# Spectral mixing block with depthwise convolution, then frequency-domain patch attention

A Trainium2 kernel in raw Bass, and a series of changes to it. Each change is traced through the code, then its result is given.

The kernel runs two residual blocks on four 64 by 64 images with 16 channels, each engine having its own hand-written instruction stream. The first block normalises, mixes in the Fourier domain on PE, transforms back through `ht` and `yy`, and applies a depthwise and projection stage whose result is `x2`. `channel_major` then transposes the normalised `x2` into PSUM, the DVE evacuates it into `tr`, and SP stores it to `padded` and `parts` in DRAM and reloads it as shifted taps in `ui` and `ui9`. A pipelined loop of 43 steps gathers tiles, forms query, key and value products, works on 8 by 8 patches and adds the result to `x2`. Semaphore counts order all engines and DMAs, and the eight PSUM banks and the `arena` buffer are reused across the stages.

## The inputs

The reference program's inputs, by name, type and shape:

~~~text
x: float32 [4, 64, 64, 16]
L0_conv_g1: float32 [16]
L0_conv_b1: float32 [16]
L0_conv_g2: float32 [16]
L0_conv_b2: float32 [16]
L0_conv_w_te: float32 [16, 32]
L0_conv_b_te: float32 [32]
L0_conv_w_fc: float32 [64, 64]
L0_conv_b_fc: float32 [64]
L0_conv_w_tp: float32 [32, 16]
L0_conv_b_tp: float32 [16]
L0_conv_w_fe: float32 [16, 32]
L0_conv_b_fe: float32 [32]
L0_conv_w_dw: float32 [3, 3, 1, 32]
L0_conv_b_dw: float32 [32]
L0_conv_w_fp: float32 [32, 16]
L0_conv_b_fp: float32 [16]
L1_conv_w_hidden: float32 [16, 192]
L1_conv_w_qkv: float32 [3, 3, 192, 192]
L1_conv_w_out: float32 [64, 16]
L1_conv_ln1_scale: float32 [16]
L1_conv_ln1_bias: float32 [16]
L1_conv_ln2_scale: float32 [64]
L1_conv_ln2_bias: float32 [64]
~~~

## The kernel

This version passes the check below. Parts that the changes do not touch are left out, as marked.

~~~python
from contextlib import ExitStack
import numpy as np
import concourse.bass as bass
from concourse import mybir
F32, BF16 = mybir.dt.float32, mybir.dt.bfloat16
ACT = mybir.ActivationFunctionType
ALU = mybir.AluOpType
AX = mybir.AxisListType
P = 128
NB, S, C = 4, 64, 16
G2 = NB // 2
H0 = 32
U = S // 2 + 1
S2 = S + 2
HID = 192
CH = HID // 3
SL, NC = 32, 30
TAPS = 9
SLOTS = 8 + 2
FULL = P // C
UV = U * S
EPS0, EPS1 = 1e-3, 1e-6
NX = 4
NW = S // NX
WJ = NX + 2
KW = WJ * C + WJ
WARM = 7
FPN = 96
def columns(*sizes):
    at, place = 0, {}
    for name, n in sizes:
        place[name] = (at, at + n)
        at += n
    return place, at
FIRST, NFIRST = columns(("f1c", 2 * U), ("f1s", 2 * U), ("mask", 2 * NB), ("sign", 1))
MORE, NMORE = columns(("dre", S), ("dim", S), ("selre", S), ("selim", S), ("ev", 2 * S), ("e2re", P), ("e2im", P), ("ident", P),
                      ("dq", P), ("inv", P), ("mean", 2 * C))
TAPC, NTAPC = columns(("rep", KW), ("onessel", KW), ("one1", KW))
SPLIT = [(d, w) for w in range(3) for d in range(3) if (d, w) != (2, 2)]
VECS = "b_te b1 g1 b_fc g2 b2 b_dw ln2_scale ln2_bias ln1_scale ln1_bias".split()
WTS, NWTS = columns(("teT", NB * C), ("te", H0), ("fc", 4 * H0), ("fc2", 4 * H0), ("vecs", len(VECS)), ("tp", 2 * C), ("fe", H0),
                    ("bfe", H0), ("dw", 3 * NX * H0), ("wfp", FPN), ("wo", 2 * C), ("b_tp", C), ("b_fp", C), ("hid", 2 * H0))
def constants():
    first, more, taps = np.zeros((P, NFIRST)), np.zeros((P, NMORE)), np.zeros((C, NTAPC))
    def put(name, a):
        for place, k in ((FIRST, first), (MORE, more), (TAPC, taps)):
            if name in place:
                lo, hi = place[name]
                k[:a.shape[0], lo:hi] = a.reshape(a.shape[0], hi - lo)
# ... lines 50 to 95 left out
    def tile(m):
        t = np.zeros((8, 2, 8, 2, 64))
        for q in range(2):
            t[:, q, :, q, :] = m.reshape(64, 8, 8).transpose(2, 1, 0)
        return t.reshape(P, P)
# ... lines 101 to 103 left out
    put("rep", np.concatenate([np.tile(np.eye(C), (1, WJ)), np.zeros((C, WJ))], 1))
    put("onessel", np.concatenate([np.zeros((C, WJ * C)), np.ones((C, WJ))], 1))
    put("one1", np.concatenate([np.zeros((1, WJ * C)), np.ones((1, WJ))], 1))
    ones = np.zeros((WJ, NW, NB, S2))
    for j in range(WJ):
        for t in range(NW):
# ... lines 110 to 112 left out
def laid_out(i):
    w = np.zeros((P, NWTS), np.float32)
    def put(name, a, row=0, at=0):
        lo = WTS[name][0] + at
        w[row:row + a.shape[0], lo:lo + a.shape[1]] = a
    for b in range(NB):
        put("teT", i["L0_conv_w_te"].T, at=C * b)
    put("te", i["L0_conv_w_te"])
    for r in range(2):
        put("fc", i["L0_conv_w_fc"][H0 * r:H0 * r + H0], at=2 * H0 * r)
        put("fc2", i["L0_conv_w_fc"][0:H0], at=2 * H0 * r)
    copies = {"g1": 8, "b_fc": 2, "b_dw": 4, "ln2_scale": 2, "ln2_bias": 2, "ln1_scale": 8, "ln1_bias": 8}
    for n, v in enumerate(VECS):
        a = i[("L1_conv_" if v.startswith("ln") else "L0_conv_") + v]
        put("vecs", np.tile(a, copies.get(v, 1))[:, None], at=n)
    for q in range(4):
# ... lines 129 to 133 left out
    put("bfe", i["L0_conv_b_fe"][None])
    for dy in range(3):
        for xx in range(NX):
            for dx in range(3):
                j = xx + dx
                for row, n in ((j * C, C), (WJ * C + j, 1)):
                    put("dw", np.broadcast_to(i["L0_conv_w_dw"][dy, dx], (n, H0)), row, H0 * (NX * dy + xx))
    put("b_tp", np.broadcast_to(i["L0_conv_b_tp"], (P, C)))
    put("b_fp", np.broadcast_to(i["L0_conv_b_fp"], (P, C)))
    for q in range(2):
        put("hid", i["L1_conv_w_hidden"][:, 96 * q:96 * q + 96].T, at=H0 * q)
    wq = i["L1_conv_w_qkv"].transpose(2, 1, 0, 3).reshape(2, HID // 2, TAPS * HID).transpose(1, 0, 2)
    return w, np.ascontiguousarray(wq)
def two_blocks(nc, x, weights, wqkv, first, more, taps, ones_rows, out):
    with ExitStack() as ctx:
        def sb(name, shape, dtype=F32):
            return ctx.enter_context(nc.sbuf_tensor(name, shape, dtype))
        def sem(name):
            return ctx.enter_context(nc.semaphore(name))
        bank = [ctx.enter_context(nc.psum_tensor(f"bank{i}", [P, 512], F32)) for i in range(8)]
        padded = nc.dram_tensor("padded", (C, NB, SLOTS, 8 * S2), F32, kind="Internal").ap()
        parts = nc.dram_tensor("parts", (3, C, NB, 8, 8 * S2), BF16, kind="Internal").ap()
        kf, km, kt, wt = sb("kf", [P, NFIRST]), sb("km", [P, NMORE]), sb("kt", [C, NTAPC]), sb("wt", [P, NWTS])
        def const(name, rows=P):
            for place, k in ((FIRST, kf), (MORE, km), (TAPC, kt), (WTS, wt)):
                if name in place:
                    lo, hi = place[name]
                    return k[0:min(rows, k.shape[0]), lo:hi]
        def vec(name, rows=P):
            n = WTS["vecs"][0] + VECS.index(name)
            return wt[0:rows, n:n + 1]
        xt = sb("xt", [P, G2, S, C])
        x1 = sb("x1", [P, G2, S, C])
        x2 = sb("x2", [P, G2, S, C])
        xc = sb("xc", [P, G2, S, C])
        sq = sb("sq", [P, G2, S, C])
        zp = sb("zp", [P, G2, S2, C])
        st = sb("st", [P, G2, 4, S])
        spec = sb("spec", [P, 2 * UV])
        f1 = spec[:, 0:UV].rearrange("p (u b c) -> p u b c", u=U, b=NB)
        hc = spec[:, UV:2 * UV]
        tr = sb("tr", [P, G2, 2, 10, S2])
        UW = S * S2
        arena = sb("arena", [P, 4 * UW])
        sp = arena[:, 0:UV]
        gl = arena[:, 2176:2176 + 4096].rearrange("p (i b n) -> p i b n", i=2, b=NB)
        ht = arena[:, 6272:6272 + 4096].rearrange("p (u n) -> p u n", u=S)
        yy = arena[:, 10368:10368 + 4096].rearrange("p (j q r x) -> p j q r x", j=8, q=4, r=2)
        uw = arena[:, 0:NW * NB * S2].rearrange("p (t b y) -> p t b y", t=NW, b=NB)
        gd = arena[:, 4224:4224 + NW * NB * S].rearrange("p (t b y) -> p t b y", t=NW, b=NB)
        ui = arena[:, :].rearrange("p (i z n) -> p i z n", i=2, z=2)[:, :, 0, :].rearrange("p i (x t y) -> p i x t y", x=8, t=8)
        ui9 = arena[:, 3 * UW:4 * UW].bitcast(BF16).rearrange("p (i x t y) -> p i x t y", i=2, x=8, t=8)
        smix = sb("smix", [P, 2 * NB])
        wmix1 = sb("wmix1", [P, NB, 2, 2 * H0])
        hb = sb("hb", [H0, 2])
        wmix2 = sb("wmix2", [P, 2 * C])
# ... lines 190 to 197 left out
        wc9 = sb("wc9", [P, HID], BF16)
        tr9 = sb("tr9", [P, 2, 3, 10, S2], BF16)
        wo1 = sb("wo1", [P, 2 * C])
        wo2 = sb("wo2", [P, 2 * C])
# ... lines 202 to 231 left out
        st9_dma = [sem(f"st9_dma{b}") for b in range(NB)]
        part_act, part_dve = sem("part_act"), sem("part_dve")
        im_first, im_ld = sem("im_first"), [sem("im_ld0"), sem("im_ld1")]
        tiled, qk_mm, qk_ev, v_mm, v_ev = sem("tiled"), sem("qk_mm"), sem("qk_ev"), sem("v_mm"), sem("v_ev")
        f_mm, k_ev, prod, comb, p_mm, p_ev, o_mm, o_ev, osq, vo_done = map(
            sem, "f_mm k_ev prod comb p_mm p_ev o_mm o_ev osq vo_done".split())
# ... lines 238 to 241 left out
        def spans(n):
            return slice(512 * n, min(512 * n + 512, UV))
        def f1_bank(j):
            return bank[(0, 1, 2, 3, 4, 0, 1, 2)[j]]
        def f1_evac(copy, j):
            g, c4 = divmod(j, 4)
            src = f1_bank(j)[:, 0:4 * 2 * U].rearrange("p (c b u) -> p c b u", c=4, b=2)
            return copy(f1[:, :, 2 * g:2 * g + 2, 4 * c4:4 * c4 + 4].rearrange("p u b c -> p c b u"), src)
        def w_evac(copy, j):
            g, t4 = divmod(j, 4)
            src = bank[t4][0:WJ * C, :].rearrange("p (t b y) -> p t b y", t=4, b=2)
            return copy(uw[0:WJ * C, 4 * t4:4 * t4 + 4, 2 * g:2 * g + 2, 1:S + 1], src)
        def xs(h):
            return slice(S // 2 * h, S // 2 * (h + 1))
        def half_no(k, g, h):
            return 2 * (G2 * k + g) + h + 1
        def part_of(i):
            return tr9[:, :, i, 1:9, 1:S + 1]
        def left_of(g):
            return xc[:, g].rearrange("p x c -> p (x c)").rearrange("p (b t y) -> p b t y", b=2, t=8)
        def x1_bank(j):
            return bank[(4, 5, 2, 3)[j]]
        def unit_banks(u):
            return (bank[6], bank[7]) if u < 7 else (bank[0], bank[1])
        def token_bank(u, i):
            return bank[6 + i] if u < 7 else bank[3 + i]
        def gd_of(j):
            g, t4 = divmod(j, 4)
            return gd[:, 4 * t4:4 * t4 + 4, 2 * g:2 * g + 2, :]
        @block.sync
        def _(sp_):
            xin = x.rearrange("(g b) y x c -> g (b y) x c", g=G2)
            sp_.dma_start(xt[:, 0], xin[0]).then_inc(ld_x0, 16)
            sp_.dma_start(xt[:, 1], xin[1]).then_inc(ld_x1, 16)
            sp_.dma_start(km[:, :], more).then_inc(ld_more, 16)
            sp_.dma_start(wq[:, :, :, :].rearrange("p q t n -> p q (t n)"), wqkv).then_inc(ld_q, 16)
            sp_.wait_ge(wfold_ready, 1)
            for t in range(FULL):
                j, e = divmod(t, 2)
                sp_.dma_start(wc[C * t:C * t + C, :], wfold[32 * j:32 * j + C, HID * e:HID * e + HID]).then_inc(wc_ld, 16)
            sp_.wait_ge(w9_split, 1)
            for r, (_, part) in enumerate(SPLIT):
                sp_.dma_start(wc9[C * r:C * r + C, :], w9s[:, part, :]).then_inc(wc_ld, 16)
            sp_.wait_ge(m2_mm, 5)
            sp_.dma_start(uw[WJ * C:KW, :, :, :].rearrange("p t b y -> p (t b y)"), ones_rows).then_inc(ld_ones, 16)
            for b in range(NB):
                g, b2 = divmod(b, 2)
                if b2 == 0:
                    sp_.wait_ge(tr_ev, 2 * (g + 1))
                    for s in range(SLOTS):
                        lane, t0 = (s - 1) % 8, 1 + (s - 1) // 8
                        src = tr[C * lane:C * lane + C, g].rearrange("p b t y -> p b (t y)")[:, :, S2 * t0:S2 * (t0 + 8)]
                        sp_.dma_start(padded[:, 2 * g:2 * g + 2, s, :], src).then_inc(st_dma[g], 16)
                sp_.wait_ge(part_dve, 2 * g + 2)
                for s in range(2, SLOTS):
                    lane, t0 = (s - 1) % 8, 1 + (s - 1) // 8
                    src = tr9[C * lane:C * lane + C, b2].rearrange("p i t y -> p i (t y)")[:, :, S2 * t0:S2 * (t0 + 8)]
                    sp_.dma_start(parts[:, :, b, s - 2].rearrange("i c n -> c i n"), src).then_inc(st9_dma[b], 16)
                if b >= 2:
                    sp_.wait_ge(tiled, 8 * (b - 1))
                sp_.wait_ge(st_dma[g], 16 * SLOTS)
                if b == 1:
                    sp_.wait_ge(fp_mm, 8)
                for t0, t1, done in ((0, 4, im_first), (4, 8, im_ld[0])) if b == 0 else ((0, 8, im_ld[b % 2]),):
                    at, w = S2 * t0, S2 * (t1 - t0) - 2
                    for t in range(FULL):
                        dx, dy = divmod(t, 3)
                        dst = ui[C * t:C * t + C, 1 - b % 2].rearrange("p x t y -> p x (t y)")
                        sp_.dma_start(dst[:, :, at:at + w], padded[:, b, dx:dx + 8, dy + at:dy + at + w]).then_inc(done, 16)
                    sp_.wait_ge(st9_dma[b], 16 * 8)
                    rows = parts[:, :, b].rearrange("i c x n -> (i c) x n")
                    for row, n in ((0, 3 * C), (3 * C, 3 * C), (6 * C, 2 * C)):
                        dst = ui9[row:row + n, 1 - b % 2].rearrange("p x t y -> p x (t y)")
                        sp_.dma_start(dst[:, :, at:at + w], rows[0:n, :, 2 + at:2 + at + w]).then_inc(done, 16)
            ov = out.rearrange("(g b) y x c -> g (b y) x c", g=G2)
            for u in range(8):
                g, q = divmod(u, 4)
                sp_.wait_ge(out_add, u + 1)
                sp_.dma_start(ov[g, 32 * q:32 * q + 32], ot[32 * q:32 * q + 32, g]).then_inc(out_st, 16)
            sp_.wait_ge(out_st, 16 * 8)
        @block.gpsimd
        def _(pool):
            pool.memset(eps[:, 0:1], EPS0).then_inc(ready0, 1)
            pool.memset(eps[:, 1:2], EPS1).then_inc(ready0, 1)
            pool.memset(ht[:, U:S, :], 0.0).then_inc(ready0, 1)
            pool.memset(zp[:, :, 0:S2:S2 - 1, :], 0.0).then_inc(zp_zero, 1)
            pool.wait_ge(ld_first, 16)
            pool.wait_ge(ld_w, 16)
            pool.tensor_scalar(smix[:, :], const("mask"), vec("g1"), None, ALU.mult).then_inc(smix_done, 1)
            pool.memset(tr[:, :, :, :, :], 0.0).then_inc(tr_zero, 1)
            pool.memset(tr9[:, :, :, :, :], 0.0).then_inc(zero9, 1)
            def per_channel(name):
                return const(name).rearrange("p (a c) -> p a c", a=1).broadcast_to([P, S // 2, C])
            pool_links = [0]
            def pool_link(ins_):
                ins_.then_inc(pool_chain, 1)
                pool_links[0] += 1
                pool.wait_ge(pool_chain, pool_links[0])
            def split(left, a, part, signal):
                pool_link(pool.tensor_copy(part[0], a))
                pool_link(pool.tensor_tensor(left, a, part[0], ALU.subtract))
                pool_link(pool.tensor_copy(part[1], left))
                pool.tensor_tensor(part[2], left, part[1], ALU.subtract).then_inc(signal, 1)
            pool.wait_ge(w9_ready, 1)
            split(w9[:, 1, :], w9[:, 0, :], [w9s[:, i, :] for i in range(3)], w9_split)
# ... lines 347 to 350 left out
            pool.wait_ge(m2_mm, 5)
            pool.memset(uw[0:WJ * C, :, :, 0:S2:S2 - 1], 0.0).then_inc(uw_zero, 1)
            for g in range(G2):
                for h in range(2):
                    pool.wait_ge(centred, half_no(1, g, h))
                    pool.tensor_tensor(x1[:, g, xs(h)], x1[:, g, xs(h)], per_channel("b_fp"), ALU.add).then_inc(x1b_done, 1)
            def times_v(m):
                u, k = divmod(m, 4)
                pool.wait_ge(o_ev, m + 1)
                if u >= 2:
                    pool.wait_ge(r_mm, u - 1)
                pool.tensor_tensor(vo[:, u % 2, k, :], vs[:, u % 2, k, :], os_[:, u % 2, k, :], ALU.mult).then_inc(vo_done, 1)
# ... lines 363 to 373 left out
        def _(act):
# ... lines 375 to 377 left out
            tables = []
            def load_table(func):
                act.activation(eps[:, 2 + len(tables):3 + len(tables)], eps[:, 0:1], func)
                tables.append(func)
            def square(k, g, halves=(0, 1)):
                for h in halves:
                    act.wait_ge(centred, half_no(k, g, h))
                    act.activation(sq[:, g, xs(h)], xc[:, g, xs(h)], ACT.Square).then_inc(squared, 1)
            def deviation(k, g, halves=(0, 1)):
                for h in halves:
                    act.wait_ge(var_sum, half_no(k, g, h))
                    act.activation(st[:, g, 2, xs(h)], st[:, g, 1, xs(h)], ACT.Sqrt, bias=eps[:, k // 2:k // 2 + 1],
                                   scale=1.0 / C).then_inc(sd_done, 1)
            def part(g, i):
                if i == 0:
                    act.wait_ge(zero9, 1)
                    act.wait_ge(tr_ev, 2 * g + 2)
                    if g == 1:
                        act.wait_ge(st9_dma[0], 16 * 8)
                        act.wait_ge(st9_dma[1], 16 * 8)
                    act.copy(part_of(0), tr[:, g, :, 1:9, 1:S + 1]).then_inc(part_act, 1)
                else:
                    act.wait_ge(part_dve, 2 * g + 1)
                    act.copy(part_of(1), left_of(g)).then_inc(part_act, 1)
            act.wait_ge(ready0, 2)
            load_table(ACT.Sqrt)
            square(0, 0)
            deviation(0, 0)
            square(0, 1)
            deviation(0, 1)
            for j in (1, 3):
                act.wait_ge(f1_mm, j + 1)
                f1_evac(act.copy, j).then_inc(f1_act, 1)
            act.wait_ge(ld_w, 16)
            act.wait_ge(ld_taps, 16)
            act.activation(feg[:, :], const("fe", C), ACT.Copy, scale=vec("g2", C)).then_inc(fe_ready, 1)
            act.activation(brep[:, :], const("onessel", C), ACT.Copy, scale=vec("b2", C)).then_inc(fe_ready, 1)
            act.activation(wo1[:, :], const("wo"), ACT.Copy, scale=vec("ln2_scale")).then_inc(wo_ready, 1)
            act.activation(wo2[:, :], const("wo"), ACT.Copy, scale=vec("ln2_bias")).then_inc(wo_ready, 1)
# ... lines 417 to 419 left out
            act.wait_ge(te_mm, 1)
            for b in range(NB):
                for s in range(2):
                    act.activation(wmix1[:, b, s, :], bank[7][:, 0:2 * H0], ACT.Copy,
                                   scale=smix[:, NB * s + b:NB * s + b + 1]).then_inc(mix_ready, 1)
            act.activation(hb[:, 0:1], bank[7][0:H0, 64:65], ACT.Identity, bias=vec("b_te", H0)).then_inc(act_chain, 1)
            act.wait_ge(act_chain, 1)
# ... lines 427 to 434 left out
            for n in range(5):
                w = spans(n).stop - spans(n).start
                for b in range(NB):
                    act.wait_ge(m1_mm, NB * n + b + 1)
                    if n >= 2:
                        act.wait_ge(m2_mm, n - 1)
# ... lines 441 to 528 left out
        def _(dve):
            done = [0]
            def link(ins_):
                ins_.then_inc(chain, 1)
                done[0] += 1
                dve.wait_ge(chain, done[0])
            def bc(a):
                return a.rearrange("p (x a) -> p x a", a=1).broadcast_to([P, S // 2, C])
            def centre(g, h, src):
                link(dve.tensor_reduce(out=st[:, g, 0, xs(h)], in_=src[:, g, xs(h)], axis=AX.X, op=ALU.add))
                dve.scalar_tensor_tensor(out=xc[:, g, xs(h)], in0=bc(st[:, g, 0, xs(h)]), scalar=-1.0 / C, in1=src[:, g, xs(h)],
                                         op0=ALU.mult, op1=ALU.add).then_inc(centred, 1)
            def variance(k, g):
                for h in range(2):
                    dve.wait_ge(squared, half_no(k, g, h))
                    dve.tensor_reduce(out=st[:, g, 1, xs(h)], in_=sq[:, g, xs(h)], axis=AX.X, op=ALU.add).then_inc(var_sum, 1)
            def normalise(k, g, dst):
                for h in range(2):
                    dve.wait_ge(sd_done, half_no(k, g, h))
                    link(dve.reciprocal(st[:, g, 3, xs(h)], st[:, g, 2, xs(h)]))
                    dve.tensor_tensor(dst[:, xs(h)], xc[:, g, xs(h)], bc(st[:, g, 3, xs(h)]), ALU.mult).then_inc(z_done, 1)
            def split(g):
                tr_in, left = tr[:, g, :, 1:9, 1:S + 1], left_of(g)
                dve.wait_ge(tr_mm, 2 * g + 2)
                dve.wait_ge(part_act, 2 * g + 1)
                dve.tensor_tensor(left, tr_in, part_of(0), ALU.subtract).then_inc(part_dve, 1)
                dve.wait_ge(part_act, 2 * g + 2)
                dve.tensor_tensor(part_of(2), left, part_of(1), ALU.subtract).then_inc(part_dve, 1)
            dve.wait_ge(ld_x0, 16)
            for h in range(2):
# ... lines 559 to 588 left out
            for g in range(G2):
# ... lines 590 to 602 left out
                normalise(1, g, zp[:, g, 1:S + 1])
            dve.wait_ge(wc_ld, 16 * (FULL + len(SPLIT)))
            for g in range(G2):
                for j in range(4 * g, 4 * g + 4):
# ... lines 607 to 610 left out
                    if t4 == 2:
                        dve.wait_ge(x1b_done, 2 * g + 2)
                    dve.wait_ge(fp_mm, j + 1)
                    dve.tensor_tensor(tx(x2), bank[j][:, 0:4 * FPN].rearrange("p (t n) -> p t n", t=4)[:, :, 0:NX * C],
                                      tx(x1), ALU.add).then_inc(x2_done, 1)
                    if j % 2 == 1:
                        dve.wait_ge(x2_done, j + 1)
                        centre(g, t4 // 2, x2)
                variance(2, g)
                normalise(2, g, xc[:, g])
                if g == 0:
                    for j in (6, 7):
                        dve.wait_ge(w_mm, j + 1)
                        w_evac(dve.tensor_copy, j).then_inc(w_dve, 1)
                if g == 0:
                    dve.wait_ge(tr_zero, 1)
                for i in range(2):
                    dve.wait_ge(tr_mm, 2 * g + i + 1)
                    dve.tensor_scalar(tr[:, g, :, 1 + 4 * i:5 + 4 * i, 1:S + 1], bank[2 * g + i][:, :].rearrange("p (t b y) -> p b t y", t=4, b=2),
                                      vec("ln1_scale"), vec("ln1_bias"), ALU.mult, ALU.add).then_inc(tr_ev, 1)
                if g == 0:
                    split(0)
            def gather(n):
                u, k = divmod(n, 4)
                b, yh = divmod(u, 2)
                if n == 0:
                    dve.wait_ge(im_first, 16 * (FULL + 3))
                if n == 2 or n % 8 == 0 and n > 0:
                    dve.wait_ge(im_ld[b % 2], 16 * (FULL + 3) * (b // 2 + 1))
                if n >= 2:
                    dve.wait_ge(v_mm, n - 1)
                for dst, src in ((tile, ui), (tile9, ui9)):
                    for h in range(2):
                        a = src[:, 1 - b % 2, :, 2 * k + h, 32 * yh:32 * yh + 32].rearrange("p x (t y) -> p t x y", t=2)
                        o = dve.tensor_copy(dst[:, n % 2, h::2].rearrange("p t (x y) -> p t x y", x=8), a)
                o.then_inc(tiled, 1)
            def add_result(u):
                g, q = divmod(u, 4)
                rows = slice(32 * q, 32 * q + 32)
                for i in range(2):
                    dve.wait_ge(t_mm, 2 * u + i + 1)
                    res = lambda a: a[rows, g].rearrange("p (k e) c -> p k e c", k=8)[:, :, 4 * i:4 * i + 4, :]
                    o = dve.tensor_tensor(res(ot), token_bank(u, i)[0:32, :].rearrange("p (e k c) -> p k e c", e=4, k=8),
                                          res(x2), ALU.add)
                o.then_inc(out_add, 1)
            gather(0)
            for n in range(32 + 11):
# ... lines 658 to 699 left out
        def _(pe):
            mm = pe.matmul
            def keep_warm(times, a, free=6, cols=512):
                for _ in range(times):
                    mm(bank[free][:, 0:cols], a[:, 0:P], a[:, 0:cols], start=True, stop=True)
# ... lines 705 to 711 left out
            def depthwise_weights():
                pe.wait_ge(ld_taps, 16)
                pe.wait_ge(fe_ready, 2)
                mm(bank[6][0:KW, 0:H0], const("rep", C), feg[:, :], start=True, stop=False)
                mm(bank[6][0:KW, 0:H0], brep[:, :], const("fe", C), start=False, stop=False)
                mm(bank[6][0:KW, 0:H0], const("one1", 1), const("bfe", 1), start=False, stop=True).then_inc(dw_w_mm, 1)
            def conv_weights():
                pe.wait_ge(ld_q, 16)
                hid = const("hid", HID // 2).rearrange("p (q n) -> p q n", q=2)
                for j in range(4):
                    for q in range(2):
                        mm(bank[6][32 * j:32 * j + 32, 0:2 * HID], hid[:, q, :], wq[:, q, 2 * j:2 * j + 2, :].rearrange("p t n -> p (t n)"),
                           start=(q == 0), stop=(q == 1))
                for q in range(2):
                    last = mm(bank[5][0:32, 0:HID], hid[:, q, :], wq[:, q, FULL, :], start=(q == 0), stop=(q == 1))
                last.then_inc(wc_mm, 1)
# ... lines 728 to 753 left out
            def ht_step(m):
                pe.wait_ge(m2_ev, m + 1)
                if m >= 2:
                    pe.wait_ge(ht_ev, m - 1)
                for u in range(8 * m, min(8 * m + 8, U)):
                    for r, name in enumerate(("selre", "selim")):
                        last = mm(bank[2 + m % 2][64 * r:64 * r + 64, S * (u % 8):S * (u % 8) + S],
                                  hc[:, S * u:S * u + S], const(name), start=True, stop=True)
                last.then_inc(ht_mm, 1)
            def mix2(n):
                w = spans(n).stop - spans(n).start
                pe.wait_ge(gelu1, NB * n + NB)
                if n >= 2:
                    pe.wait_ge(m2_ev, n - 1)
                for b in range(NB):
                    last = mm(bank[n % 2][H0 * b:H0 * b + H0, 0:w], wmix2[:, :], gl[:, n % 2, b, 0:w], start=True, stop=True)
                last.then_inc(m2_mm, 1)
# ... lines 771 to 773 left out
            for n in range(5):
                w = spans(n).stop - spans(n).start
                pe.wait_ge(f2_ev, 5 if n == 0 else n + 1)
                for b in range(NB):
                    if n >= 1:
                        pe.wait_ge(gelu1, NB * (n - 1) + b + 1)
                    if n == 0:
                        mm(bank[4 + b][:, 0:1], const("fc2", H0), hb[:, 1:2], start=True, stop=True)
# ... lines 782 to 793 left out
            def inverse_x(g):
                for j in range(4 * g, 4 * g + 4):
                    for c in range(4):
                        for b2 in range(2):
                            last = mm(bank[j % 4][64 * b2:64 * b2 + 64, P * c:P * c + P], ht[:, :, C * (2 * g + b2) + 4 * (j % 4) + c],
                                      const("ev"), start=True, stop=True)
                    last.then_inc(i1_mm, 1)
            def inverse_y(g):
                pe.wait_ge(i1_dve, 2)
                pe.wait_ge(i1_act, 2 + 4 * g)
                if g == 1:
                    pe.wait_ge(w_act, 4)
                for j in range(2 * g, 2 * g + 2):
                    cols = slice(32 * (j % 2), 32 * (j % 2) + 32)
                    for r, name in enumerate(("e2re", "e2im")):
                        src = yy[:, 4 * g:4 * g + 4, :, r, cols].rearrange("p j q x -> p (j q) x")
                        last = mm(x1_bank(j)[:, :], const(name), src, start=(r == 0), stop=(r == 1))
                    last.then_inc(i2_mm, 1)
# ... lines 812 to 816 left out
            def windows(g):
                pe.wait_ge(z_done, half_no(1, g, 1))
                for t4 in range(4):
                    if g == 1:
                        pe.wait_ge(x2_done, t4 + 1)
                    for t in range(4):
                        x0 = NX * (4 * t4 + t)
                        last = pe.transpose(bank[t4][0:WJ * C, P * t:P * t + P], zp[:, g, x0:x0 + WJ, :].rearrange("p x c -> p (x c)"),
                                            const("ident"))
                    last.then_inc(w_mm, 1)
            def depthwise(j):
                g, t4 = divmod(j, 4)
                if g == 0:
                    pe.wait_ge(w_act, t4 + 1)
                    pe.wait_ge(x1_done, 2)
                    pe.wait_ge(wdw_ready, 1)
                else:
                    if t4 < 2:
                        pe.wait_ge(w_act, j + 1)
                    else:
                        pe.wait_ge(w_dve, t4 - 1)
                    pe.wait_ge(gelu2, j - 3)
                for dy in range(3):
                    last = mm(bank[4 + t4][:, :], wdw[:, dy].rearrange("p x h -> p (x h)"), uw[0:KW, 4 * t4:4 * t4 + 4, 2 * g:2 * g + 2, dy:dy + S],
                              start=(dy == 0), stop=(dy == 2))
                last.then_inc(dw_mm, 1)
            def project(j):
                g, t4 = divmod(j, 4)
                pe.wait_ge(gelu2, j + 1)
                if j in (2, 3):
                    pe.wait_ge(x1_done, j + 1)
                for t in range(4):
                    last = mm(bank[j][:, FPN * t:FPN * (t + 1)], gd[:, 4 * t4 + t, 2 * g:2 * g + 2, :].rearrange("p b y -> p (b y)"),
                              const("wfp"), start=True, stop=True)
                last.then_inc(fp_mm, 1)
            def channel_major(g):
                for i in range(2):
                    pe.wait_ge(z_done, half_no(2, g, i))
                    for t in range(4):
                        x0 = 8 * (4 * i + t)
                        last = pe.transpose(bank[2 * g + i][:, P * t:P * t + P], xc[:, g, x0:x0 + 8, :].rearrange("p x c -> p (x c)"), const("ident"))
                    last.then_inc(tr_mm, 1)
# ... lines 859 to 861 left out
            pe.wait_ge(ld_ones, 16)
            depthwise(0)
            depthwise(1)
            inverse_y(1)
            depthwise(2)
            project(0)
            depthwise(3)
            for j in range(1, 4):
                project(j)
            windows(1)
            depthwise(4)
            depthwise(5)
            channel_major(0)
            depthwise(6)
            project(4)
            depthwise(7)
            for j in range(5, 8):
                project(j)
            pe.wait_ge(x2_done, 7)
            keep_warm(4, km)
            channel_major(1)
            keep_warm(3, km)
            def unit_products(src, u, ks):
                r0, r1 = unit_banks(u)
                dst, lo, w = {id(os_): (r0, 0, const("mean")), id(oq): (r0, 256, const("mean")),
                              id(vs): (r1, 256, wo1[:, :]), id(vo): (r1, 0, wo1[:, :])}[id(src)]
                for k in ks:
                    last = mm(dst[32 * k:32 * k + 32, lo:lo + 256], w, src[:, u % 2, k, :], start=True, stop=True)
                return last
            def to_tokens(u):
                pe.wait_ge(ft_done, u + 1)
                for e in range(8):
                    src = stt[:, 7, 32 * e:32 * e + 32]
                    last = pe.transpose(token_bank(u, e // 4)[0:32, P * (e % 4):P * (e % 4) + P], src, const("ident"))
                    if e % 4 == 3:
                        last.then_inc(t_mm, 1)
            pe.wait_ge(tr_ev, 4)
            pe.wait_ge(x2_done, 8)
            pe.wait_ge(wo_ready, 2)
            pe.wait_ge(wc_ld, 16 * (FULL + len(SPLIT)))
            for n in range(32 + 11):
                if n < 32:
                    u, k = divmod(n, 4)
                    b, yh = divmod(u, 2)
                    pe.wait_ge(tiled, n + 1)
                    if n >= 2:
                        pe.wait_ge(qk_ev, n - 1)
                    for t in range(4):
                        mm(bank[n % 2][:, P * t:P * t + P], tile[:, n % 2, t, :], wc[:, 0:2 * CH], start=True, stop=False)
                        last = mm(bank[n % 2][:, P * t:P * t + P], tile9[:, n % 2, t, :], wc9[:, 0:2 * CH], start=False, stop=True)
                    last.then_inc(qk_mm, 1)
                    if n >= 1:
                        pe.wait_ge(v_ev, n)
                    for i, (w, a) in enumerate(((wc, tile), (wc9, tile9))):
                        for h in range(2):
                            last = mm(bank[2][64 * h:64 * h + 64, 0:256], w[:, 2 * CH:3 * CH], a[:, n % 2, h::2, :], start=(i == 0), stop=(i == 1))
                    last.then_inc(v_mm, 1)
                m = n - 3
                if 0 <= m < 32:
# ... lines 921 to 923 left out
                    for t in range(2):
                        src = pr[:, m % 2, 2 * t:2 * t + 2].rearrange("p a r s -> p (a r s)")
                        last = pe.transpose(bank[4][:, P * t:P * t + P], src, const("ident"))
                    last.then_inc(p_mm, 1)
                m = n - 1
                if 0 <= m < 32:
# ... lines 930 to 932 left out
                    for r in range(2):
                        for t in range(2):
                            src = qk[:, m % 2, r, 2 * t:2 * t + 2, :].rearrange("p t c -> p (t c)")
                            last = mm(bank[3][:, 256 * r + P * t:256 * r + P * t + P], src, const("dq"), start=True, stop=True)
                    last.then_inc(f_mm, 1)
                if n == 34:
                    for src, ready in ((os_, o_ev), (oq, osq)):
                        pe.wait_ge(ready, 30)
                        unit_products(src, 7, range(2))
                m = n - 3
                if 0 <= m < 32:
                    pe.wait_ge(p_ev, m + 1)
                    if m >= 1:
                        pe.wait_ge(o_ev, m)
                    for t in range(2):
                        last = mm(bank[5][:, P * t:P * t + P], prt[:, m % 2, P * t:P * t + P], const("inv"), start=True, stop=True)
                    last.then_inc(o_mm, 1)
                if n >= 10 and (n - 10) % 4 == 0 and (n - 10) // 4 < 6:
                    to_tokens((n - 10) // 4)
                if n >= 7 and (n - 7) % 4 == 0 and (n - 7) // 4 < 7:
                    u = (n - 7) // 4
                    if u >= 1:
                        pe.wait_ge(out_add, u)
                    pe.wait_ge(o_ev, 4 * u + 4)
                    unit_products(os_, u, range(4))
                    pe.wait_ge(osq, 4 * u + 4)
                    unit_products(oq, u, range(4)).then_inc(s_mm, 1)
                    unit_products(vs, u, range(4))
                    pe.wait_ge(vo_done, 4 * u + 4)
                    unit_products(vo, u, range(4)).then_inc(r_mm, 1)
                if n == 32:
                    pe.wait_ge(qk_ev, 32)
                    pe.wait_ge(v_ev, 32)
                    unit_products(vs, 7, range(4))
                if n == 34:
                    to_tokens(6)
                if n == 35:
                    for src, ready in ((os_, o_ev), (oq, osq)):
                        pe.wait_ge(ready, 32)
                        last = unit_products(src, 7, range(2, 4))
                    last.then_inc(s_mm, 1)
                    pe.wait_ge(vo_done, 30)
                    pe.wait_ge(vo_last, 2)
                    unit_products(vo, 7, range(4)).then_inc(r_mm, 1)
                if n >= 8 and (n - 8) % 4 == 0 and (n - 8) // 4 < 8:
# ... lines 978 to 981 left out
                    last.then_inc(c_mm, 1)
            keep_warm(5, km, 2, 256)
            to_tokens(7)
_INS = ['x', 'L0_conv_g1', 'L0_conv_b1', 'L0_conv_g2', 'L0_conv_b2', 'L0_conv_w_te', 'L0_conv_b_te', 'L0_conv_w_fc',
# ... lines 986 to 988 left out
def kernel(**inputs):
# ... lines 990 to 996 left out
    args = [nc.dram_tensor(name, a.shape, F32, kind="ExternalInput").ap() for name, a in arrays.items()]
    out = nc.dram_tensor("out", (NB, S, S, C), F32, kind="ExternalOutput").ap()
# ... lines 999 to 1002 left out
~~~

## The check

Each version is built for the chip and then run in the instruction-level simulator with its race detector on. The run must end, and the outputs must be finite and agree with the reference within bounds. A version can fail by a data race (a PSUM bank conflict among them), a semaphore race, a deadlock, NaN or inf, wrong values, a read of memory that it has not written, or a refusal by the build. The simulator fills memory that was never written with NaN and refuses most reads of bytes that still belong to an earlier tile.

## Change 1, to the kernel above

~~~diff
--- before.py
+++ after.py
@@ -877,10 +877,10 @@
             depthwise(7)
             for j in range(5, 8):
                 project(j)
-            pe.wait_ge(x2_done, 7)
-            keep_warm(4, km)
+            keep_warm(5, km, 2)
+            pe.wait_ge(x2_done, 8)
             channel_major(1)
-            keep_warm(3, km)
+            keep_warm(1, km, 2)
             def unit_products(src, u, ks):
                 r0, r1 = unit_banks(u)
                 dst, lo, w = {id(os_): (r0, 0, const("mean")), id(oq): (r0, 256, const("mean")),
@@ -895,8 +895,7 @@
                     last = pe.transpose(token_bank(u, e // 4)[0:32, P * (e % 4):P * (e % 4) + P], src, const("ident"))
                     if e % 4 == 3:
                         last.then_inc(t_mm, 1)
-            pe.wait_ge(tr_ev, 4)
-            pe.wait_ge(x2_done, 8)
+            pe.wait_ge(tr_ev, 2)
             pe.wait_ge(wo_ready, 2)
             pe.wait_ge(wc_ld, 16 * (FULL + len(SPLIT)))
             for n in range(32 + 11):
@@ -951,7 +950,9 @@
                     to_tokens((n - 10) // 4)
                 if n >= 7 and (n - 7) % 4 == 0 and (n - 7) // 4 < 7:
                     u = (n - 7) // 4
-                    if u >= 1:
+                    if u == 0:
+                        pe.wait_ge(tr_ev, 4)
+                    else:
                         pe.wait_ge(out_add, u)
                     pe.wait_ge(o_ev, 4 * u + 4)
                     unit_products(os_, u, range(4))
~~~

The change points the `keep_warm` matmuls around `channel_major(1)` at `bank[2]`, moves the `x2_done` wait to a full count before `channel_major(1)`, and defers the `tr_ev` wait of 4 to the first unit's products. Two things are to be checked: whether `bank[2]` holds the transposes of `channel_major(1)` until they are evacuated into `tr`, and whether the loop's first `bank[2]` products follow that evacuation.

`channel_major(1)` transposes into `bank[2 * g + i]`: first `bank[2]`, raising `tr_mm` to 3, then `bank[3]`, raising it to 4. The DVE's `tensor_scalar` into `tr` waits for `tr_mm` 3 and then reads `bank[2]`. The next PE instruction after the transposes is `keep_warm(1, km, 2)`, a `start=True` matmul over all 128 partitions and 512 columns of `bank[2]`.

PE's last wait on the DVE before that matmul is `z_done` at `half_no(2, 1, 1)`, which is 12. The DVE raises it in `normalise`, ahead of its read of `bank[2]`. `pe.wait_ge(tr_ev, 2)` stands after the matmul and covers only group 0. Nothing orders the PE write after the DVE read, so both can be in the same bank and quadrants at once, and the warm-up product can replace transposes not yet in `tr`.

The loop's first `bank[2]` products wait for `tiled` 1. `gather(0)` raises it behind both evacuations on the DVE's strict FIFO queue, so that place holds. The unordered matmul comes earlier and is a data race.

Verdict: it fails with a data race.

Result: the version failed with a data race.

~~~text
PsumBankConflict: PSUM bank conflict (core 0): PE WRITE(bank2) and the earlier DVE READ(bank2) both use PSUM bank 2, partitions 0-31, and nothing orders them: the earlier instruction is DVE instruction #101 and engine PE is only synchronized with DVE instructions through #100. Two engines may not access one 2048-byte PSUM bank within the same 32-partition quadrant at the same time, reads included and whether or not their bytes overlap (here partitions 0-127 on DVE and 0-127 on PE): the bank is one single-ported RAM per partition and the hardware does not arbitrate. On trn2 the NEFF runs to completion and NRT reports TRAINIUM_NC_ERROR_TYPE_PSUM_COLLISION (NRT_EXEC_COMPLETED_WITH_ERR, code 1004), a colliding read can return corrupted data and a colliding Activation or DVE write is mostly dropped; measured for every pairing of a PE write, an Activation read or write and a DVE read or write in one block, clean across quadrants and across banks. Order the two with a semaphore wait, or put them on different banks. (neuron-cc's scheduler fences such pairs, in a pass concourse does not run; Tile serializes the accesses to each PSUM bank.)
[cut]
~~~

## Change 2, to the kernel above

~~~diff
--- before.py
+++ after.py
@@ -151,8 +151,8 @@
         def sem(name):
             return ctx.enter_context(nc.semaphore(name))
         bank = [ctx.enter_context(nc.psum_tensor(f"bank{i}", [P, 512], F32)) for i in range(8)]
-        padded = nc.dram_tensor("padded", (C, NB, SLOTS, 8 * S2), F32, kind="Internal").ap()
-        parts = nc.dram_tensor("parts", (3, C, NB, 8, 8 * S2), BF16, kind="Internal").ap()
+        padded = nc.dram_tensor("padded", (SLOTS, C, NB, 8 * S2), F32, kind="Internal").ap()
+        parts = nc.dram_tensor("parts", (NB, 8, C, 3, 8 * S2), BF16, kind="Internal").ap()
         kf, km, kt, wt = sb("kf", [P, NFIRST]), sb("km", [P, NMORE]), sb("kt", [C, NTAPC]), sb("wt", [P, NWTS])
         def const(name, rows=P):
             for place, k in ((FIRST, kf), (MORE, km), (TAPC, kt), (WTS, wt)):
@@ -284,35 +284,45 @@
                 sp_.dma_start(wc9[C * r:C * r + C, :], w9s[:, part, :]).then_inc(wc_ld, 16)
             sp_.wait_ge(m2_mm, 5)
             sp_.dma_start(uw[WJ * C:KW, :, :, :].rearrange("p t b y -> p (t b y)"), ones_rows).then_inc(ld_ones, 16)
-            for b in range(NB):
-                g, b2 = divmod(b, 2)
-                if b2 == 0:
-                    sp_.wait_ge(tr_ev, 2 * (g + 1))
-                    for s in range(SLOTS):
-                        lane, t0 = (s - 1) % 8, 1 + (s - 1) // 8
-                        src = tr[C * lane:C * lane + C, g].rearrange("p b t y -> p b (t y)")[:, :, S2 * t0:S2 * (t0 + 8)]
-                        sp_.dma_start(padded[:, 2 * g:2 * g + 2, s, :], src).then_inc(st_dma[g], 16)
-                sp_.wait_ge(part_dve, 2 * g + 2)
-                for s in range(2, SLOTS):
-                    lane, t0 = (s - 1) % 8, 1 + (s - 1) // 8
-                    src = tr9[C * lane:C * lane + C, b2].rearrange("p i t y -> p i (t y)")[:, :, S2 * t0:S2 * (t0 + 8)]
-                    sp_.dma_start(parts[:, :, b, s - 2].rearrange("i c n -> c i n"), src).then_inc(st9_dma[b], 16)
-                if b >= 2:
-                    sp_.wait_ge(tiled, 8 * (b - 1))
-                sp_.wait_ge(st_dma[g], 16 * SLOTS)
-                if b == 1:
-                    sp_.wait_ge(fp_mm, 8)
-                for t0, t1, done in ((0, 4, im_first), (4, 8, im_ld[0])) if b == 0 else ((0, 8, im_ld[b % 2]),):
-                    at, w = S2 * t0, S2 * (t1 - t0) - 2
-                    for t in range(FULL):
-                        dx, dy = divmod(t, 3)
-                        dst = ui[C * t:C * t + C, 1 - b % 2].rearrange("p x t y -> p x (t y)")
-                        sp_.dma_start(dst[:, :, at:at + w], padded[:, b, dx:dx + 8, dy + at:dy + at + w]).then_inc(done, 16)
-                    sp_.wait_ge(st9_dma[b], 16 * 8)
-                    rows = parts[:, :, b].rearrange("i c x n -> (i c) x n")
-                    for row, n in ((0, 3 * C), (3 * C, 3 * C), (6 * C, 2 * C)):
-                        dst = ui9[row:row + n, 1 - b % 2].rearrange("p x t y -> p x (t y)")
-                        sp_.dma_start(dst[:, :, at:at + w], rows[0:n, :, 2 + at:2 + at + w]).then_inc(done, 16)
+            def store_padded(g):
+                sp_.wait_ge(tr_ev, 2 * (g + 1))
+                for s0, s1, lane, t0 in ((1, 9, 0, 1), (0, 1, 7, 0), (9, 10, 0, 2)):
+                    sp_.dma_start(padded[s0:s1, :, 2 * g:2 * g + 2, :].rearrange("s c b n -> (s c) b n"),
+                                  tr[C * lane:C * (lane + s1 - s0), g, :, t0:t0 + 8, :].rearrange("p b t y -> p b (t y)")).then_inc(st_dma[g], 16)
+            def store_parts(b):
+                sp_.wait_ge(part_dve, 2 * (b // 2) + 2)
+                for s0, s1, lane, t0 in ((2, 9, 1, 1), (9, 10, 0, 2)):
+                    sp_.dma_start(parts[b, s0 - 2:s1 - 2].rearrange("s c i n -> (s c) i n"),
+                                  tr9[C * lane:C * (lane + s1 - s0), b % 2, :, t0:t0 + 8, :].rearrange("p i t y -> p i (t y)")).then_inc(st9_dma[b], 16)
+            def load_taps(b, t0, t1, done):
+                at, w = S2 * t0, S2 * (t1 - t0) - 2
+                sp_.wait_ge(st_dma[b // 2], 16 * 3)
+                for t in range(FULL):
+                    dx, dy = divmod(t, 3)
+                    dst = ui[C * t:C * t + C, 1 - b % 2].rearrange("p x t y -> p x (t y)")
+                    sp_.dma_start(dst[:, :, at:at + w], padded[dx:dx + 8, :, b, dy + at:dy + at + w].rearrange("s c n -> c s n")).then_inc(done, 16)
+            def load_last(b, t0, t1, done):
+                at, w = S2 * t0, S2 * (t1 - t0) - 2
+                sp_.wait_ge(st9_dma[b], 16 * 2)
+                for r, (part, _) in enumerate(SPLIT):
+                    dst = ui9[C * r:C * r + C, 1 - b % 2].rearrange("p x t y -> p x (t y)")
+                    sp_.dma_start(dst[:, :, at:at + w], parts[b, :, :, part, 2 + at:2 + at + w].rearrange("s c n -> c s n")).then_inc(done, 16)
+            store_padded(0)
+            load_taps(0, 0, 4, im_first)
+            store_parts(0)
+            load_last(0, 0, 4, im_first)
+            load_taps(0, 4, 8, im_ld[0])
+            load_last(0, 4, 8, im_ld[0])
+            store_parts(1)
+            sp_.wait_ge(fp_mm, 8)
+            load_taps(1, 0, 8, im_ld[1])
+            load_last(1, 0, 8, im_ld[1])
+            store_padded(1)
+            for b in (2, 3):
+                store_parts(b)
+                sp_.wait_ge(tiled, 8 * (b - 1))
+                load_taps(b, 0, 8, im_ld[b % 2])
+                load_last(b, 0, 8, im_ld[b % 2])
             ov = out.rearrange("(g b) y x c -> g (b y) x c", g=G2)
             for u in range(8):
                 g, q = divmod(u, 4)
@@ -393,8 +403,8 @@
                     act.wait_ge(zero9, 1)
                     act.wait_ge(tr_ev, 2 * g + 2)
                     if g == 1:
-                        act.wait_ge(st9_dma[0], 16 * 8)
-                        act.wait_ge(st9_dma[1], 16 * 8)
+                        act.wait_ge(st9_dma[0], 16 * 2)
+                        act.wait_ge(st9_dma[1], 16 * 2)
                     act.copy(part_of(0), tr[:, g, :, 1:9, 1:S + 1]).then_inc(part_act, 1)
                 else:
                     act.wait_ge(part_dve, 2 * g + 1)
~~~

The change reorders the dimensions of `padded` and `parts`, merges their stores into fewer DMAs, and issues the last-tap loads into `ui9` one per `SPLIT` entry. Two things are to be checked: whether each slot of `padded` and `parts` is stored and loaded with the same lane and row offset, and whether the `im_first` and `im_ld` waits in `gather` cover every load they guard.

In the removed loop slot 0 takes lane 7 with `t0` 0, slots 1 to 8 take lanes 0 to 7 with `t0` 1, and slot 9 takes lane 0 with `t0` 2. `store_padded` lists exactly these, and `store_parts` lists slots 2 to 8 on lanes 1 to 7 and slot 9 on lane 0. The part numbers in `SPLIT` run 0, 1, 2, 0, 1, 2, 0, 1, which are the removed row blocks. The layout holds.

`FULL` is 8 and `SPLIT` has 8 entries. `load_taps(0, 0, 4, im_first)` and `load_last(0, 0, 4, im_first)` therefore post 16 DMAs, 256 in all. `gather(0)` still waits for `16 * (FULL + 3)`, which is 176, so eleven of the sixteen suffice.

The Trainium skill's DMA page says that only the full count shows all data landed. Different sets of completions can meet 176, a semaphore race, while `gather(0)` copies all 128 partitions of `ui9`. The `im_ld` waits, 176 against 256 and later 352 against 512, share the fault but come later on the DVE.

Verdict: it fails with a semaphore race.

Result: the version failed with a semaphore race.

~~~text
SemaphoreRace: DVE (I-1547) waits for semaphore $168 im_first >= 176, which can be met by SP (I-81) (incremented it to 16), SP (I-82) (incremented it to 32), SP (I-83) (incremented it to 48), SP (I-84) (incremented it to 64), SP (I-85) (incremented it to 80), SP (I-86) (incremented it to 96), SP (I-87) (incremented it to 112), SP (I-88) (incremented it to 128), SP (I-93) (incremented it to 144), SP (I-94) (incremented it to 160), SP (I-95) (incremented it to 176) and also by SP (I-81) (incremented it to 16), SP (I-82) (incremented it to 32), SP (I-83) (incremented it to 48), SP (I-84) (incremented it to 64), SP (I-85) (incremented it to 80), SP (I-86) (incremented it to 96), SP (I-87) (incremented it to 112), SP (I-88) (incremented it to 128), SP (I-98) (incremented it to 224), SP (I-99) (incremented it to 240), SP (I-100) (incremented it to 256): on hardware the wait may pass after either.
~~~

## Change 3, to the kernel above

~~~diff
--- before.py
+++ after.py
@@ -895,8 +895,7 @@
                     last = pe.transpose(token_bank(u, e // 4)[0:32, P * (e % 4):P * (e % 4) + P], src, const("ident"))
                     if e % 4 == 3:
                         last.then_inc(t_mm, 1)
-            pe.wait_ge(tr_ev, 4)
-            pe.wait_ge(x2_done, 8)
+            pe.wait_ge(tr_ev, 2)
             pe.wait_ge(wo_ready, 2)
             pe.wait_ge(wc_ld, 16 * (FULL + len(SPLIT)))
             for n in range(32 + 11):
@@ -951,7 +950,9 @@
                     to_tokens((n - 10) // 4)
                 if n >= 7 and (n - 7) % 4 == 0 and (n - 7) // 4 < 7:
                     u = (n - 7) // 4
-                    if u >= 1:
+                    if u == 0:
+                        pe.wait_ge(tr_ev, 4)
+                    else:
                         pe.wait_ge(out_add, u)
                     pe.wait_ge(o_ev, 4 * u + 4)
                     unit_products(os_, u, range(4))
~~~

The change lowers the `tr_ev` wait before the main PE loop to 2, drops the `x2_done` wait of 8 there, and waits for `tr_ev` 4 before the first unit's products. Two things are to be checked: whether the first products into `bank[2]` and `bank[3]` follow the evacuation of `channel_major(1)`, and whether every `bank[7]` write follows the DVE's last `x2` read of it.

`channel_major(1)` fills `bank[2]` and `bank[3]`, and the DVE reads them in the third and fourth `tr_ev` evacuations. The loop first writes `bank[2]` at n = 0 with the value products and `bank[3]` at n = 1. Both stand behind `pe.wait_ge(tiled, n + 1)`. `tiled` 1 comes from the last copy of `gather(0)`, which the DVE issues after all four evacuations. The Trainium skill's PSUM page states that the VectorE queue is strict FIFO, so `tiled` 1 follows both reads. The remaining `tr_ev` wait of 2 covers `bank[0]` and `bank[1]`.

`bank[7]` is last read for `x2` at j = 7. Afterwards `keep_warm` writes `bank[6]`, behind `pe.wait_ge(x2_done, 7)`. The next `bank[7]` write is `unit_products(vs, u, range(4))` at n = 7, where `unit_banks(0)` gives `bank[6]` and `bank[7]`. There u is 0, so `pe.wait_ge(tr_ev, 4)` runs first. The fourth `tr_ev` belongs to group 1's evacuation, behind the j = 7 read on the same queue. Each of these banks is free when next written.

Verdict: it passes the check.

Result: the version passed the check.

## Change 4, to the kernel above

~~~diff
--- before.py
+++ after.py
@@ -151,8 +151,8 @@
         def sem(name):
             return ctx.enter_context(nc.semaphore(name))
         bank = [ctx.enter_context(nc.psum_tensor(f"bank{i}", [P, 512], F32)) for i in range(8)]
-        padded = nc.dram_tensor("padded", (C, NB, SLOTS, 8 * S2), F32, kind="Internal").ap()
-        parts = nc.dram_tensor("parts", (3, C, NB, 8, 8 * S2), BF16, kind="Internal").ap()
+        padded = nc.dram_tensor("padded", (SLOTS, C, NB, 8 * S2), F32, kind="Internal").ap()
+        parts = nc.dram_tensor("parts", (NB, 8, C, 3, 8 * S2), BF16, kind="Internal").ap()
         kf, km, kt, wt = sb("kf", [P, NFIRST]), sb("km", [P, NMORE]), sb("kt", [C, NTAPC]), sb("wt", [P, NWTS])
         def const(name, rows=P):
             for place, k in ((FIRST, kf), (MORE, km), (TAPC, kt), (WTS, wt)):
@@ -284,35 +284,45 @@
                 sp_.dma_start(wc9[C * r:C * r + C, :], w9s[:, part, :]).then_inc(wc_ld, 16)
             sp_.wait_ge(m2_mm, 5)
             sp_.dma_start(uw[WJ * C:KW, :, :, :].rearrange("p t b y -> p (t b y)"), ones_rows).then_inc(ld_ones, 16)
-            for b in range(NB):
-                g, b2 = divmod(b, 2)
-                if b2 == 0:
-                    sp_.wait_ge(tr_ev, 2 * (g + 1))
-                    for s in range(SLOTS):
-                        lane, t0 = (s - 1) % 8, 1 + (s - 1) // 8
-                        src = tr[C * lane:C * lane + C, g].rearrange("p b t y -> p b (t y)")[:, :, S2 * t0:S2 * (t0 + 8)]
-                        sp_.dma_start(padded[:, 2 * g:2 * g + 2, s, :], src).then_inc(st_dma[g], 16)
-                sp_.wait_ge(part_dve, 2 * g + 2)
-                for s in range(2, SLOTS):
-                    lane, t0 = (s - 1) % 8, 1 + (s - 1) // 8
-                    src = tr9[C * lane:C * lane + C, b2].rearrange("p i t y -> p i (t y)")[:, :, S2 * t0:S2 * (t0 + 8)]
-                    sp_.dma_start(parts[:, :, b, s - 2].rearrange("i c n -> c i n"), src).then_inc(st9_dma[b], 16)
-                if b >= 2:
-                    sp_.wait_ge(tiled, 8 * (b - 1))
-                sp_.wait_ge(st_dma[g], 16 * SLOTS)
-                if b == 1:
-                    sp_.wait_ge(fp_mm, 8)
-                for t0, t1, done in ((0, 4, im_first), (4, 8, im_ld[0])) if b == 0 else ((0, 8, im_ld[b % 2]),):
-                    at, w = S2 * t0, S2 * (t1 - t0) - 2
-                    for t in range(FULL):
-                        dx, dy = divmod(t, 3)
-                        dst = ui[C * t:C * t + C, 1 - b % 2].rearrange("p x t y -> p x (t y)")
-                        sp_.dma_start(dst[:, :, at:at + w], padded[:, b, dx:dx + 8, dy + at:dy + at + w]).then_inc(done, 16)
-                    sp_.wait_ge(st9_dma[b], 16 * 8)
-                    rows = parts[:, :, b].rearrange("i c x n -> (i c) x n")
-                    for row, n in ((0, 3 * C), (3 * C, 3 * C), (6 * C, 2 * C)):
-                        dst = ui9[row:row + n, 1 - b % 2].rearrange("p x t y -> p x (t y)")
-                        sp_.dma_start(dst[:, :, at:at + w], rows[0:n, :, 2 + at:2 + at + w]).then_inc(done, 16)
+            def store_padded(g):
+                sp_.wait_ge(tr_ev, 2 * (g + 1))
+                for s0, s1, lane, t0 in ((1, 9, 0, 1), (0, 1, 7, 0), (9, 10, 0, 2)):
+                    sp_.dma_start(padded[s0:s1, :, 2 * g:2 * g + 2, :].rearrange("s c b n -> (s c) b n"),
+                                  tr[C * lane:C * (lane + s1 - s0), g, :, t0:t0 + 8, :].rearrange("p b t y -> p b (t y)")).then_inc(st_dma[g], 16)
+            def store_parts(b):
+                sp_.wait_ge(part_dve, 2 * (b // 2) + 2)
+                for s0, s1, lane, t0 in ((2, 9, 1, 1), (9, 10, 0, 2)):
+                    sp_.dma_start(parts[b, s0 - 2:s1 - 2].rearrange("s c i n -> (s c) i n"),
+                                  tr9[C * lane:C * (lane + s1 - s0), b % 2, :, t0:t0 + 8, :].rearrange("p i t y -> p i (t y)")).then_inc(st9_dma[b], 16)
+            def load_taps(b, t0, t1, done):
+                at, w = S2 * t0, S2 * (t1 - t0) - 2
+                sp_.wait_ge(st_dma[b // 2], 16 * 3)
+                for t in range(FULL):
+                    dx, dy = divmod(t, 3)
+                    dst = ui[C * t:C * t + C, 1 - b % 2].rearrange("p x t y -> p x (t y)")
+                    sp_.dma_start(dst[:, :, at:at + w], padded[dx:dx + 8, :, b, dy + at:dy + at + w].rearrange("s c n -> c s n")).then_inc(done, 16)
+            def load_last(b, t0, t1, done):
+                at, w = S2 * t0, S2 * (t1 - t0) - 2
+                sp_.wait_ge(st9_dma[b], 16 * 2)
+                for r, (part, _) in enumerate(SPLIT):
+                    dst = ui9[C * r:C * r + C, 1 - b % 2].rearrange("p x t y -> p x (t y)")
+                    sp_.dma_start(dst[:, :, at:at + w], parts[b, :, :, part, 2 + at:2 + at + w].rearrange("s c n -> c s n")).then_inc(done, 16)
+            store_padded(0)
+            load_taps(0, 0, 4, im_first)
+            store_parts(0)
+            load_last(0, 0, 4, im_first)
+            load_taps(0, 4, 8, im_ld[0])
+            load_last(0, 4, 8, im_ld[0])
+            store_parts(1)
+            sp_.wait_ge(fp_mm, 8)
+            load_taps(1, 0, 8, im_ld[1])
+            load_last(1, 0, 8, im_ld[1])
+            store_padded(1)
+            for b in (2, 3):
+                store_parts(b)
+                sp_.wait_ge(tiled, 8 * (b - 1))
+                load_taps(b, 0, 8, im_ld[b % 2])
+                load_last(b, 0, 8, im_ld[b % 2])
             ov = out.rearrange("(g b) y x c -> g (b y) x c", g=G2)
             for u in range(8):
                 g, q = divmod(u, 4)
@@ -393,8 +403,8 @@
                     act.wait_ge(zero9, 1)
                     act.wait_ge(tr_ev, 2 * g + 2)
                     if g == 1:
-                        act.wait_ge(st9_dma[0], 16 * 8)
-                        act.wait_ge(st9_dma[1], 16 * 8)
+                        act.wait_ge(st9_dma[0], 16 * 2)
+                        act.wait_ge(st9_dma[1], 16 * 2)
                     act.copy(part_of(0), tr[:, g, :, 1:9, 1:S + 1]).then_inc(part_act, 1)
                 else:
                     act.wait_ge(part_dve, 2 * g + 1)
@@ -634,9 +644,9 @@
                 u, k = divmod(n, 4)
                 b, yh = divmod(u, 2)
                 if n == 0:
-                    dve.wait_ge(im_first, 16 * (FULL + 3))
+                    dve.wait_ge(im_first, 16 * (FULL + len(SPLIT)))
                 if n == 2 or n % 8 == 0 and n > 0:
-                    dve.wait_ge(im_ld[b % 2], 16 * (FULL + 3) * (b // 2 + 1))
+                    dve.wait_ge(im_ld[b % 2], 16 * (FULL + len(SPLIT)) * (b // 2 + 1))
                 if n >= 2:
                     dve.wait_ge(v_mm, n - 1)
                 for dst, src in ((tile, ui), (tile9, ui9)):
~~~

The change reorders `padded` and `parts`, merges their stores, loads `ui9` once per `SPLIT` entry, and restates the `st_dma`, `st9_dma`, `im_first` and `im_ld` counts. Two things are to be checked: whether every restated wait equals the increments of the DMAs it guards, and whether `load_taps(0, 0, 4, im_first)`, now issued before the `part_dve` wait, writes only `arena` bytes whose earlier readers have finished.

`store_padded` posts 3 DMAs per group and `store_parts` 2 per image, matching the waits of `16 * 3` and `16 * 2`. Each `load_taps` and `load_last` pair posts 8 + 8 DMAs, or 256. `gather` waits for 256 on `im_first`, and for 256 and then 512 on each `im_ld`. Image 2's loads are issued behind `tiled` 8, which follows the DVE's n = 2 wait, so they cannot fill the first 256 of `im_ld[0]`. All counts agree.

Image 0 loads into index 1 of `ui`, `arena` columns 8448 to 12671. `uw` ends before 4224 and `gd` before 8320; the overlap is with `ht` (6272 to 10367) and `yy` (10368 to 14463). `inverse_y(1)` reads `yy`, the evacuated products that `inverse_x` makes from `ht`.

`inverse_y(1)` stands ahead of `channel_major(0)` on PE, and the Trainium skill's TensorE page states that matmuls complete in program order. `store_padded(0)` waits for `tr_ev` 2, whose evacuations wait for that transpose's `tr_mm` 2. `load_taps` is issued behind this wait, so the old readers have finished.

Verdict: it passes the check.

Result: the version passed the check.

## Change 5, on top of change 4

~~~diff
--- before.py
+++ after.py
@@ -403,8 +403,8 @@
                     act.wait_ge(zero9, 1)
                     act.wait_ge(tr_ev, 2 * g + 2)
                     if g == 1:
-                        act.wait_ge(st9_dma[0], 16 * 2)
-                        act.wait_ge(st9_dma[1], 16 * 2)
+                        act.wait_ge(st9_dma[0], 16 * 8)
+                        act.wait_ge(st9_dma[1], 16 * 8)
                     act.copy(part_of(0), tr[:, g, :, 1:9, 1:S + 1]).then_inc(part_act, 1)
                 else:
                     act.wait_ge(part_dve, 2 * g + 1)
~~~

The change sets the two `st9_dma` waits that ACT makes in `part` for the second group to `16 * 8`, leaving the merged stores of `store_parts` as they are. Two things are to be checked: whether `st9_dma[0]` and `st9_dma[1]` each reach the awaited count, and whether `tr9` is overwritten for the second group only after the first group's stores have read it.

In the version it starts from, `store_parts(b)` loops over two tuples and posts two DMAs, so `st9_dma[b]` rises by 2 × 16 = 32. It is called once per image, and no other DMA increments these semaphores. `st9_dma[0]` therefore stops at 32, and so does `st9_dma[1]`. For g = 1, ACT now waits for `16 * 8`, which is 128, on each. The wait on `st9_dma[0]` comes first in ACT's program and can never pass; the one on `st9_dma[1]` has the same fault behind it.

The overwrite of `tr9` for the second group begins with the `act.copy` into `part_of(0)` after those waits. It never issues, so the first group's stores are not endangered, but `part_act` stays at 2. The DVE's `split` needs `part_act` `2 * g + 1`, which is 3, before its first subtraction, so `part_dve` stays at 2. SP's `store_parts(2)` waits for `part_dve` 4. Its later stores would raise only `st9_dma[2]` and `st9_dma[3]`. ACT, DVE and SP are parked, and the run cannot end.

Verdict: it deadlocks.

Result: the version deadlocked.

~~~text
DeadlockException: Deadlock detected!
simulate(): machine quiescent with 5 timeline(s) still parked — deadlock:
  Core 0: ACT is stuck at I-744 (EventSemaphore, just before kernel.py:408): st9_dma0 (Sem162) is 32 and must be >= 128. Everything found on this core that adds to it has run; SP I-91 (DMACopy, kernel.py:295) is the last in program order.
  Core 0: PE is stuck at I-2734 (EventSemaphore, just before kernel.py:958): p_ev (Sem181) is 3 and must be >= 4. ACT I-751 (TensorCopy, kernel.py:501) would add 1, but comes 5 instructions after I-744, where ACT is stuck; 28 more instructions would add to it.
[cut]
~~~
